# A change to a kernel

A Trainium2 kernel in raw Bass. Each change is traced through the code before it is run; then its result is given, and at the end why.

## The inputs

From the reference program:

~~~python
kernel_name = 'mk_adaln_ffn_d1_seqx_r8_1f7107'
~~~

The reference program's inputs, by name, type and shape:

~~~text
x: float32 [32, 32, 256]
itok_B_1_198: int32 [32]
L0_cond_weights: float32 [200, 32, 32]
L0_ffn_gate_w: float32 [256, 8]
L0_ffn_w1: float32 [8, 256, 1024]
L0_ffn_b1: float32 [8, 1024]
L0_ffn_w2: float32 [8, 1024, 256]
L0_ffn_b2: float32 [8, 256]
L0_ffn_wd: float32 [8, 256, 32]
L0_ffn_wu: float32 [8, 32, 256]
L0_ffn_sw1: float32 [256, 1024]
L0_ffn_sb1: float32 [1024]
L0_ffn_sw2: float32 [1024, 256]
L0_ffn_sb2: float32 [256]
L0_ffn_swd: float32 [256, 32]
L0_ffn_swu: float32 [32, 256]
~~~

## The kernel

This version passes the check below. Parts that the changes do not touch are left out, as marked.

~~~python
from contextlib import ExitStack
import concourse.bass as bass
from concourse import mybir
F32 = mybir.dt.float32
F32R = mybir.dt.float32r
BF16 = mybir.dt.bfloat16
I32 = mybir.dt.int32
U32 = mybir.dt.uint32
ALU = mybir.AluOpType
ACT = mybir.ActivationFunctionType
AX_X = mybir.AxisListType.X
P = 128
B, C, D = 32, 32, 256
T = B * C
NT = T // P
SPT = P // C
E, K = 8, 2
H = 4 * D
RANK = 32
CAP = int(T * 1.25 / E)
SLOTS = K * CAP
SHARED_SCALE = 0.2
KD = D // P
NF = H // P
HT = NF + 1
HALF = T // 2
HTILES = HALF // P
QUARTER = HALF // 2
QTILES = QUARTER // P
EARLY = HTILES + QTILES
LAST = E + 2
ROW = D + 4
VALUES = 5
ST = (SLOTS + P - 1) // P
ST_ROWS = [min(P, SLOTS - s * P) for s in range(ST)]
LEAST = K * T // E
TILES = [ST] * (E - 1) + [LEAST // P]
SCATTERS = sum(TILES)
CHUNKS = 4
WIDE = 2
FC = H // CHUNKS
FT = NF // CHUNKS
FEW = 2 * P + P // 4
STEP = P // 8
COUNT_AT = 4
MAP_AT = 2
TOKENS_AFTER = (3, 4, 5, 6)
ROWS_FROM = E // 2
STEPS_AT = (2, 4)
SIZES = [FEW - STEP * sum(r >= s for s in STEPS_AT) for r in range(E)]
WARM_UP = 4
WARM_ON = 20
TURN_D = C // 2
ON_ACT, ON_POOL = (3, 2), (1, 0)
OUT_OF_REACH = -1.0e30
PAST_END = float(1 << 20)
N_BIAS1, N_SBIAS1 = E * NF, NF
N_BIAS = N_BIAS1 + N_SBIAS1
LOW = 3 * RANK
LOW_GATE = LOW + 2 * E
def build(nc, x, itok, cond_w, gate_w, w1, b1, w2, b2, wd, wu, sw1, sb1, sw2, sb2, swd, swu, out, slot_rows, cond_rows):
    with ExitStack() as ctx:
        def sb(name, shape, dt=F32):
            return ctx.enter_context(nc.sbuf_tensor(name, shape, dt))
        def bank(name):
            return ctx.enter_context(nc.psum_tensor(name, [P, 512], F32))
        def sem(name):
            return ctx.enter_context(nc.semaphore(name))
# ... lines 69 to 73 left out
        before = sb("before", [P, P], BF16)
# ... lines 75 to 125 left out
        empty_row = sb("empty_row", [P, D])
        warm_act = sb("warm_act", [P, 1])
        x_in = sb("x_in", [P, NT, D])
        cond_g = sb("cond_g", [B, C * C])
        cond_diag = sb("cond_diag", [P, NT, P])
        token_row = sb("token_row", [P, NT, D])
        base = sb("base", [P, NT, D])
# ... lines 133 to 135 left out
        xs_h = sb("xs_h", [P, KD, SLOTS], F32R)
        xs_l = sb("xs_l", [P, KD, SLOTS], F32R)
# ... lines 138 to 144 left out
        wd_raw = sb("wd_raw", [P, KD, RANK])
        w2_raw = sb("w2_raw", [P, NF, D])
        wu_raw = sb("wu_raw", [P, D])
        w1_h = [sb(f"w1_h{i}", [P, KD, H], F32R) for i in range(2)]
        w1_l = [sb(f"w1_l{i}", [P, KD, H], F32R) for i in range(2)]
        wd_h = [sb(f"wd_h{i}", [P, KD, 3, RANK], F32R) for i in range(2)]
        wd_l = [sb(f"wd_l{i}", [P, KD, 3, RANK], F32R) for i in range(2)]
        w2_h = [sb(f"w2_h{i}", [P, NF, D], F32R) for i in range(2)]
        w2_l = [sb(f"w2_l{i}", [P, NF, D], F32R) for i in range(2)]
        wu_s = [sb(f"wu_s{i}", [P, D], F32R) for i in range(2)]
        gelu_f = sb("gelu_f", [P, 3, HALF])
# ... lines 156 to 158 left out
        hid_h = sb("hid_h", [P, NF, HALF], F32R)
        hid_l = sb("hid_l", [P, NF, HALF], F32R)
        low_s = sb("low_s", [P, HALF], F32R)
        low_last = xct_h[:, 0, 0:QUARTER]
        itok_in = sem("itok_in")
        x_loaded = [sem(f"x_loaded{h}") for h in range(2)]
        gate_in = sem("gate_in")
# ... lines 166 to 194 left out
        low_ready = sem("low_ready")
# ... lines 196 to 218 left out
        wd_hi = sem("wd_hi")
        wd_lo = sem("wd_lo")
        w2_hi = sem("w2_hi")
        w2_lo = sem("w2_lo")
        wu_hi = sem("wu_hi")
        wu_lo = sem("wu_lo")
        hid_made = sem("hid_made")
        hid_gelu = sem("hid_gelu")
        hid_split = sem("hid_split")
        low_last_gelu = sem("low_last_gelu")
# ... lines 229 to 235 left out
        slots_turned = sem("slots_turned")
        slots_hi = sem("slots_hi")
        slots_lo = sem("slots_lo")
# ... lines 239 to 242 left out
        out_v = out[0:T, :].rearrange("(t p) f -> p t f", p=P)
        spare_v = out[T:T + SLOTS, :].rearrange("(p j) f -> p j f", p=64)
        cond_v = cond_w.rearrange("s c d -> s (c d)")
        cond_dc = cond_g[:, :].rearrange("b (c d) -> b d c", c=C)
        diag_v = cond_t.rearrange("c (d t g) -> c g t d", d=C, g=SPT)
        sw1_v = sw1.rearrange("(k p) f -> p k f", p=P)
        swd_v = swd.rearrange("(k p) r -> p k r", p=P)
# ... lines 250 to 253 left out
        w2_v = w2.rearrange("e (t p) f -> e p t f", p=P)
        wd_v = wd.rearrange("e (k p) r -> e p k r", p=P)
        def hid_count(u, j):
            return u * HT + (j + 1) - (1 if u == LAST else 0)
        def diag_part(h, g):
            t = slice(h * HTILES, (h + 1) * HTILES)
            return cond_diag[g * C:(g + 1) * C, t, g * C:g * C + TURN_D], diag_v[:, g, t, 0:TURN_D]
        def spread_part(h, g):
            t = slice(h * HTILES, (h + 1) * HTILES)
            spread = y_ps[1][0:C, :].rearrange("c (d t g) -> c g t d", t=NT, g=SPT)
            return cond_diag[g * C:(g + 1) * C, t, g * C + TURN_D:(g + 1) * C], spread[:, g, t, :]
        def hid_before(v):
            return v * HT
        def wd_pair(v, par):
            if v > 0:
                return wd_h[par][:, :, :, :], wd_l[par][:, :, :, :]
            return [w[:, :, 0:LOW].rearrange("p k (g r) -> p k g r", g=3) for w in (low_gate_h, low_gate_l)]
        def made_count(u, j):
            if u == 1 and j == 0:
                return 2
            return hid_count(u, j) + (1 if u == 0 and j > 0 else 0)
        def hid_banks(u):
            if u == 0:
                six = [hid_ps[2], y_ps[1], y_ps[0], hid_ps[0], hid_ps[1], turn_ps[1]]
                return six + six[:HT - len(six)]
            if u == 1:
                return [row_ps] + [hid_ps[j % 3] for j in range(1, HT)]
            return turn_ps + hid_ps + turn_ps[:1] + hid_ps
        def hid_bank(u, j):
            return hid_banks(u)[j]
        def held_by(u, j):
            tiles = [i for i in range(1 if u == LAST else 0, j) if hid_banks(u)[i] is hid_banks(u)[j]]
            return tiles[-1] if tiles else None
        token_bank = [hid_bank(0, j) for j in TOKENS_AFTER]
        rows_bank = [y_ps[0], y_ps[1], row_ps]
        def rows_tiles(e):
            return [ST - 1] * (TILES[e] == ST) + list(range(ST - 1))
        TURNED_AT = 2
        def y_before(v):
            return EARLY + sum(KD if e < ROWS_FROM else TILES[e] for e in range(v - 2))
# ... lines 294 to 312 left out
            def load_second(v):
                sp.wait_ge(w2_lo, v * CHUNKS)
                sp.dma_start(w2_raw[:, :, :], w2_v[at_rank[v]] if v <= E else sw2_v).then_inc(w2_in, 16)
# ... lines 316 to 356 left out
        def _(pool):
# ... lines 358 to 361 left out
            pool.memset(ones[:, :], 1.0).then_inc(consts, 1)
            pool.wait_ge(itok_in, 16)
            pool.indirect_dma_start(
                out=cond_g[:, :], out_offset=None, in_=cond_v,
                in_offset=bass.IndirectOffsetOnAxis(ap=itok_col[:, 0:1].bitcast(U32), axis=0)).then_inc(cond_in, 16)
            pool.memset(empty_row[:, :], 0.0).then_inc(empty_made, 1)
            pool.iota(rank_of[:, :, :], pattern=[[0, NT], [-1, E]], base=E, channel_multiplier=0,
                      allow_small_or_imprecise_dtypes=True).then_inc(consts, 1)
            pool.wait_ge(consts, 2)
            pool.affine_select(out=before[:, :], in_=ones[:, :], compare_op=ALU.is_gt, fill=0.0, base=0,
# ... lines 372 to 384 left out
            pool.iota(row_of[:, :, :], pattern=[[1, E], [0, E]], base=0, channel_multiplier=0,
                      allow_small_or_imprecise_dtypes=True).then_inc(consts, 1)
            pool.iota(col_of[:, :, :], pattern=[[0, E], [1, E]], base=0, channel_multiplier=0,
                      allow_small_or_imprecise_dtypes=True).then_inc(consts, 1)
            def wd_hi_part(v, par):
                if v >= 2:
                    pool.wait_ge(hid_made, hid_before(v))
                pool.wait_ge(wd_in, 16 * (v + 1))
                pool.tensor_copy(wd_pair(v, par)[0], wd_raw[:, :, :].unsqueeze(2).to_broadcast(
                    [P, KD, 3, RANK])).then_inc(wd_hi, 1)
            def wu_hi_part(v, par):
                if v >= 2:
                    pool.wait_ge(y_made, y_before(v))
                pool.wait_ge(wu_in, 64 * (v + 1))
                pool.tensor_copy(wu_s[par][:, :], wu_raw[:, :]).then_inc(wu_hi, 1)
            def gather(e, par):
                if e >= 2:
                    pool.wait_ge(slots_turned, (e - 1) * KD)
                for s in range(TILES[e]):
                    n = ST_ROWS[s]
                    pool.indirect_dma_start(
                        out=slot_in[par][0:n, s, :], out_offset=None, in_=x_rows,
                        in_offset=bass.IndirectOffsetOnAxis(ap=slot_src[0:n, e, s:s + 1].bitcast(U32),
                                                            axis=0)).then_inc(slots_in[par], 16)
# ... lines 409 to 434 left out
            def rank(ins):
                ranks[0] += 1
                ins.then_inc(ranking, 1)
                pool.wait_ge(ranking, ranks[0])
# ... lines 439 to 470 left out
            def period(e, par):
                if e + 2 < E:
                    gather(e + 2, par)
                if e + 2 <= E:
                    wd_hi_part(e + 2, par)
                wu_hi_part(e + 2, par)
                if e == 1:
                    pool.wait_ge(base_out, 48)
                    pool.wait_ge(spare_out, 16)
                if e > 0:
                    combine(e - 1, 1 - par)
# ... lines 482 to 485 left out
        def _(act):
# ... lines 487 to 489 left out
            def w1_chunk(v, par, c, n=1):
                if c == 0:
                    act.wait_ge(w1_in, 16 * (v + 1))
                cols = slice(c * FC, (c + n) * FC)
                act.activation(w1_h[par][:, :, cols], w1_raw[:, :, cols], ACT.Copy).then_inc(w1_hi, n)
            def w2_chunk(v, par, c, n=1):
                if c == 0:
                    act.wait_ge(w2_in, 16 * (v + 1))
                    if v >= 2:
                        act.wait_ge(y_made, y_before(v))
                rows = slice(c * FT, (c + n) * FT)
                act.activation(w2_h[par][:, rows, :], w2_raw[:, rows, :], ACT.Copy).then_inc(w2_hi, n)
# ... lines 502 to 512 left out
            def xct_hi_half(h):
                for k in range(KD):
                    act.wait_ge(xct_made, h * KD + k + 1)
                    src = hid_ps[k] if h == 0 else turn_ps[k]
                    act.activation(xct_h[:, k, h * HALF:(h + 1) * HALF], src[:, :], ACT.Copy).then_inc(xct_hi, 1)
            def copy_rows(b):
                act.wait_ge(rows_made, b + 1)
                act.activation(token_row[:, 2 * b:2 * b + 2, :],
                               token_bank[b][:, :].rearrange("p (t f) -> p t f", t=2), ACT.Copy).then_inc(rows_copied, 1)
            def keep_xct(h):
                for k in range(KD):
                    act.wait_ge(xct_lo, h * KD + k + 1)
                    src = hid_ps[k] if h == 0 else turn_ps[k]
                    act.activation(xct_f[:, k, h * HALF:(h + 1) * HALF], src[:, :], ACT.Copy).then_inc(xct_kept, 1)
# ... lines 527 to 531 left out
            def gelu_tile(u, j, n, bias):
                act.wait_ge(hid_made, made_count(u, j))
                if u == 1 and j == 0:
                    act.wait_ge(y_made, HTILES)
                if u == 0 and j < 3:
                    pass
                else:
                    act.wait_ge(hid_split, hid_count(u, j) - 3)
                src = hid_bank(u, j)
                if j == 0:
                    act.activation(gelu_f[2 * RANK:3 * RANK, 0, 0:n], src[2 * RANK:3 * RANK, 0:n], ACT.Gelu)
                    act.activation(low_s[0:LOW, 0:n], src[0:LOW, 0:n], ACT.Gelu).then_inc(hid_gelu, 1)
                else:
                    act.activation(gelu_f[:, j % 3, 0:n], src[:, 0:n], ACT.Gelu, bias=bias(j - 1))
                    act.activation(hid_h[:, j - 1, 0:n], src[:, 0:n], ACT.Gelu, bias=bias(j - 1)).then_inc(hid_gelu, 1)
            def slots_hi_part():
                for k in range(KD):
                    act.activation(xs_h[:, k, :], turn_ps[k][:, 0:SLOTS], ACT.Copy).then_inc(slots_hi, 1)
            shared_bias = lambda f: bias_t[:, N_BIAS1 + f:N_BIAS1 + f + 1]
            for j in range(HT):
# ... lines 552 to 574 left out
            for c in range(CHUNKS):
                w2_chunk(1, 1, c)
                if c == 0:
                    act.wait_ge(slots_turned, KD)
                    slots_hi_part()
            def period(e, par):
                act.wait_ge(bias_sorted, min(e, 1) + 1)
                for j in range(HT):
                    gelu_tile(e + 2, j, SLOTS, lambda f: bias_s[:, e, f:f + 1])
                for c in range(0, CHUNKS, WIDE):
                    w1_chunk(e + 2, par, c, WIDE)
                    if c == 0 and e < E - 1:
                        act.wait_ge(slots_turned, e * KD + 2 * KD)
                        slots_hi_part()
                for c in range(0, CHUNKS, WIDE):
                    w2_chunk(e + 2, par, c, WIDE)
                for m in range(KD if e < ROWS_FROM else 0):
                    act.wait_ge(y_made, y_before(e + 2) + (m + 1))
                    act.activation(y_t[:, m, :], y_ps[m][:, 0:SLOTS], ACT.Copy).then_inc(y_copied, 1)
            for e in range(E):
                period(e, e % 2)
# ... lines 596 to 600 left out
        def _(dve):
# ... lines 602 to 604 left out
            dve.memset(less_high[:, :], 0.0)
            dve.memset(low_s[LOW:P, :].bitcast(F32), 0.0).then_inc(low_ready, 1)
            dve.wait_ge(low_ready, 1)
            dve.memset(less_high[RANK:2 * RANK, :], -1.0)
            dve.memset(less_high[LOW:LOW + 1, :], -1.0)
            dve.memset(low_s[LOW:LOW + 2, :].bitcast(F32), 1.0).then_inc(low_ready, 1)
            def w1_chunk(c, par, v, n=1):
                dve.wait_ge(w1_hi, v * CHUNKS + c + n)
                cols = slice(c * FC, (c + n) * FC)
                dve.tensor_tensor(w1_l[par][:, :, cols], w1_raw[:, :, cols], w1_h[par][:, :, cols].bitcast(F32),
                                  ALU.subtract).then_inc(w1_lo, n)
            def w2_chunk(c, par, v, n=1):
                dve.wait_ge(w2_hi, v * CHUNKS + c + n)
                rows = slice(c * FT, (c + n) * FT)
                dve.tensor_tensor(w2_l[par][:, rows, :], w2_raw[:, rows, :], w2_h[par][:, rows, :].bitcast(F32),
                                  ALU.subtract).then_inc(w2_lo, n)
            def wd_part(par, v):
                dve.wait_ge(wd_hi, v + 1)
                hi, lo = wd_pair(v, par)
                dve.tensor_tensor(lo, wd_raw[:, :, :].unsqueeze(2).to_broadcast([P, KD, 3, RANK]), hi.bitcast(F32),
                                  ALU.subtract).then_inc(wd_lo, 1)
            def wu_part(par, v):
                dve.wait_ge(wu_hi, v + 1)
                dve.wait_ge(low_ready, 2)
                dve.scalar_tensor_tensor(out=wu_s[par][:, :], in0=wu_s[par][:, :].bitcast(F32), scalar=less_high[:, 0:1],
                                         in1=wu_raw[:, :], op0=ALU.mult, op1=ALU.add).then_inc(wu_lo, 1)
            def split_tile(u, j, n):
                dve.wait_ge(hid_gelu, hid_count(u, j))
                if j == 0:
                    lo = slice(2 * RANK, 3 * RANK)
                    dve.tensor_tensor(low_s[lo, 0:n], gelu_f[lo, 0, 0:n], low_s[lo, 0:n].bitcast(F32),
                                      ALU.subtract).then_inc(hid_split, 1)
                else:
                    dve.tensor_tensor(hid_l[:, j - 1, 0:n], gelu_f[:, j % 3, 0:n], hid_h[:, j - 1, 0:n].bitcast(F32),
                                      ALU.subtract).then_inc(hid_split, 1)
            dve.wait_ge(cond_in, 16)
            dve.transpose(cond_t[:, 0:TURN_D * B], cond_dc[:, 0:TURN_D, :]).then_inc(cond_turned, 1)
            dve.wait_ge(cond_spread, 1)
            for h in range(2):
# ... lines 644 to 651 left out
            def xct_lo_half(h):
                for k in range(KD):
                    dve.wait_ge(xct_hi, h * KD + k + 1)
                    src = hid_ps[k] if h == 0 else turn_ps[k]
                    cols = slice(h * HALF, (h + 1) * HALF)
                    dve.tensor_tensor(xct_l[:, k, cols], src[:, :], xct_h[:, k, cols].bitcast(F32),
                                      ALU.subtract).then_inc(xct_lo, 1)
            def copy_scores(h):
                dve.wait_ge(hid_made, made_count(h, 0))
                dve.tensor_copy(scores[:, h * HALF:(h + 1) * HALF], hid_bank(h, 0)[LOW:LOW_GATE, :]).then_inc(scores_copied, 1)
# ... lines 662 to 669 left out
            def step(ins):
                steps[0] += 1
                ins.then_inc(route, 1)
                dve.wait_ge(route, steps[0])
            def over_e(ap):
                return ap.unsqueeze(2).to_broadcast([P, NT, E])
# ... lines 676 to 690 left out
            def centre():
                dve.tensor_tensor(expd[:, :, 0:E], logits[:, :, :], over_e(top[0][:, :]), ALU.subtract)
                dve.tensor_tensor(expd[:, :, E], top[1][:, :], top[0][:, :], ALU.subtract).then_inc(centred, 1)
            def make_values():
                dve.wait_ge(expd_made, 1)
                step(dve.tensor_reduce(denom[:, :], expd[:, :, 0:E], AX_X, ALU.add))
                step(dve.reciprocal(weight[:, :, 0], denom[:, :]))
                step(dve.tensor_tensor(weight[:, :, 1], expd[:, :, E], weight[:, :, 0], ALU.mult))
                step(dve.tensor_copy(values[:, :, :, 2], weight[:, :, :]))
                step(dve.tensor_tensor(weight_rest[:, :, :], weight[:, :, :], values[:, :, :, 2], ALU.subtract))
                step(dve.tensor_copy(values[:, :, :, 3], weight_rest[:, :, :]))
                step(dve.tensor_tensor(values[:, :, :, 4], weight_rest[:, :, :], values[:, :, :, 3], ALU.subtract))
# ... lines 703 to 721 left out
            def compare_places(k):
                dve.tensor_tensor(at_place[:, :, k, :], place_of[:, :, k:k + 1].to_broadcast([P, NT, P]),
                                  place_number[:, :].unsqueeze(1).to_broadcast([P, NT, P]),
                                  ALU.is_equal).then_inc(at_place_made, 1)
# ... lines 726 to 750 left out
            def sort_biases(ranks):
                n = ranks.stop - ranks.start
                dve.tensor_tensor(picks[:, ranks, :, :], bias_t[:, 0:N_BIAS1].rearrange("p (e f) -> p f e", e=E).unsqueeze(
                    1).to_broadcast([P, n, NF, E]), has_rank[:, ranks, :].unsqueeze(2).to_broadcast([P, n, NF, E]),
                    ALU.mult).then_inc(bias_picked, 1)
                dve.wait_ge(bias_picked, 1 + (ranks.start > 0))
                dve.tensor_reduce(bias_s[:, ranks, :], picks[:, ranks, :, :], AX_X, ALU.add).then_inc(bias_sorted, 1)
# ... lines 758 to 775 left out
            def shared_row(t):
                dve.wait_ge(y_made, t + 1)
                dve.scalar_tensor_tensor(out=base[:, t, :], in0=y_ps[t % 2][:, 0:D], scalar=SHARED_SCALE,
                                         in1=x_in[:, t, :], op0=ALU.mult, op1=ALU.add).then_inc(base_done, 1)
            def slots_lo_part(e):
                for k in range(KD):
                    dve.wait_ge(slots_hi, e * KD + (k + 1))
                    dve.tensor_tensor(xs_l[:, k, :], turn_ps[k][:, 0:SLOTS], xs_h[:, k, :].bitcast(F32),
                                      ALU.subtract).then_inc(slots_lo, 1)
# ... lines 785 to 794 left out
            def weigh_made(e):
                dve.wait_ge(combined, e * (16 * ST))
                dve.wait_ge(slots_sided, 1)
                for i, s in enumerate(rows_tiles(e)):
                    n = ST_ROWS[s]
                    dve.wait_ge(y_made, y_before(e + 2) + (i + 1))
                    dve.tensor_scalar(y_row[0:n, s, :], rows_bank[s][0:n, 0:D], slot_w[0:n, e, s:s + 1], None,
                                      ALU.mult).then_inc(y_weighted, 1)
# ... lines 803 to 845 left out
            def low_of_last():
                dve.wait_ge(low_last_gelu, 1)
                lo = slice(2 * RANK, LOW)
                dve.tensor_tensor(low_last[lo, :], base[lo, NT - 1, :], low_last[lo, :].bitcast(F32),
                                  ALU.subtract).then_inc(low_last_made, 1)
                dve.memset(low_last[LOW:P, :].bitcast(F32), 0.0).then_inc(low_ready, 1)
                dve.wait_ge(low_ready, 3)
                dve.memset(low_last[LOW:LOW + 2, :].bitcast(F32), 1.0).then_inc(low_last_made, 1)
            def period(e, par, rows=True):
                for j in range(HT):
                    split_tile(e + 2, j, SLOTS)
                    if e == 0 and 1 <= j < CHUNKS - 1:
                        w2_chunk(j + 1, 1, 1)
                    if e == 1 and j == HT - 1:
                        low_of_last()
                    if rows and j == 3:
                        if e - 1 < ROWS_FROM:
                            weigh_rows(e - 1, 1 - par)
                        else:
                            weigh_made(e - 1)
                    if rows and j == 2:
                        w2_chunk(CHUNKS - WIDE, 1 - par, e + 1, WIDE)
                for c in range(0, CHUNKS, WIDE):
                    w1_chunk(c, par, e + 2, WIDE)
                    if c == 0:
                        if e + 2 <= E:
                            wd_part(par, e + 2)
                        wu_part(par, e + 2)
                        if e < E - 1:
                            slots_lo_part(e + 1)
                if e == 0:
                    sort_biases(slice(1, E))
                w2_chunk(0, par, e + 2, WIDE)
            period(0, 0, rows=False)
            for e in range(1, E):
                period(e, e % 2)
            def last_row(t):
                dve.wait_ge(y_made, y_before(LAST) + (t - EARLY + 1))
                dve.wait_ge(sums_back, 16)
                for cols in [slice(0, D)] if t < NT - 1 else [slice(k * P, (k + 1) * P) for k in range(KD)]:
                    dve.scalar_tensor_tensor(out=base[:, t, cols], in0=y_ps[t % 2][:, cols], scalar=SHARED_SCALE,
                                             in1=base[:, t, cols], op0=ALU.mult, op1=ALU.add).then_inc(base_done, 1)
# ... lines 888 to 895 left out
        def _(pe):
            def three(out_ap, l_h, l_l, r_h, r_l, start, stop):
                pe.matmul(out_ap, l_h, r_h, start=start, stop=False)
                pe.matmul(out_ap, l_h, r_l, start=False, stop=False)
                return pe.matmul(out_ap, l_l, r_h, start=False, stop=stop)
# ... lines 901 to 924 left out
            def make_rows(b):
                pe.wait_ge(xct_kept, 2 * KD)
                pe.wait_ge(hid_gelu, hid_count(0, TOKENS_AFTER[b]))
                for t in (2 * b, 2 * b + 1):
                    for k in range(KD):
                        ins = pe.transpose(token_bank[b][:, (t % 2) * D + k * P:(t % 2) * D + (k + 1) * P],
                                           xct_f[:, k, t * P:(t + 1) * P], ident[:, :])
                ins.then_inc(rows_made, 1)
            def gate_tokens():
                pe.wait_ge(scores_copied, 2)
                pe.wait_ge(xct_kept, 1)
                for t in range(NT):
                    ins = pe.transpose(turn_ps[0][:, t * 2 * E:(t + 1) * 2 * E], scores[:, t * P:(t + 1) * P],
                                       ident[0:2 * E, 0:2 * E])
                ins.then_inc(logits_made, 1)
# ... lines 940 to 950 left out
            def hidden(u, j, par, v, x_h, x_l, cols, n):
                if j > 0 and (j - 1) % FT == 0:
                    pe.wait_ge(w1_lo, v * CHUNKS + ((j - 1) // FT + 1))
                if j == 0:
                    pe.wait_ge(wd_lo, v + 1)
                if u < 2 and j == 0:
                    pe.wait_ge(gate_lo, 1)
                    pe.wait_ge(xct_lo, (u + 1) * KD)
                elif held_by(u, j) is not None:
                    pe.wait_ge(hid_gelu, hid_count(u, held_by(u, j)))
                elif u == 1:
                    pe.wait_ge(hid_gelu, hid_count(0, HT - 1))
                m = P if j > 0 else LOW if u > 1 else LOW_GATE
                dst = hid_bank(u, j)[0:m, 0:n]
                for k in range(KD):
                    if j == 0 and u < 2:
                        l_h, l_l = low_gate_h[:, k, :], low_gate_l[:, k, :]
                    elif j == 0:
                        l_h, l_l = (w[:, k, :, :].rearrange("p g r -> p (g r)") for w in (wd_h[par], wd_l[par]))
                    else:
                        l_h, l_l = (w[:, k, (j - 1) * P:j * P] for w in (w1_h[par], w1_l[par]))
                    ins = three(dst, l_h, l_l, x_h[:, k, cols], x_l[:, k, cols], k == 0, k == KD - 1)
                ins.then_inc(hid_made, 1)
            def shared_out(h, t, midway=lambda: None):
                n = h * HTILES + t
                if t == 0:
                    pe.wait_ge(wu_lo, 1)
                    pe.wait_ge(hid_split, h * HT + 1)
                if n >= 2:
                    pe.wait_ge(base_done, n - 1)
                elif n == 0:
                    pe.wait_ge(hid_gelu, hid_count(0, HT - 1))
                dst = y_ps[n % 2][:, 0:D]
                cols = slice(t * P, (t + 1) * P)
                pe.matmul(dst, low_s[:, cols], wu_s[0][:, :], start=True, stop=False)
                for f in range(NF):
                    if n == 0 and f % FT == 0:
                        pe.wait_ge(w2_lo, f // FT + 1)
                    if f == NF // 2:
                        midway()
                    if t == 0:
                        pe.wait_ge(hid_split, h * HT + (f + 2))
                    ins = three(dst, hid_h[:, f, cols], hid_l[:, f, cols], w2_h[0][:, f, :], w2_l[0][:, f, :],
                                False, f == NF - 1)
                ins.then_inc(y_made, 1)
            def expert_out(e, m, par, size):
                v = e + 1
                if m == 0:
                    pe.wait_ge(w2_lo, v * CHUNKS + CHUNKS)
                    pe.wait_ge(wu_lo, v + 1)
                    if e == 0:
                        pe.wait_ge(base_done, EARLY)
                    else:
                        pe.wait_ge(y_weighted, e * ST)
                dst = y_ps[m][:, 0:size]
                cols = slice(m * P, (m + 1) * P)
                pe.wait_ge(hid_split, hid_count(e + 2, 0))
                pe.matmul(dst, wu_s[par][:, cols], low_s[:, 0:size], start=True, stop=False)
                for f in range(NF):
                    if m == 0:
                        pe.wait_ge(hid_split, hid_count(e + 2, f + 1))
                    ins = three(dst, w2_h[par][:, f, cols], w2_l[par][:, f, cols], hid_h[:, f, 0:size],
                                hid_l[:, f, 0:size], False, f == NF - 1)
                ins.then_inc(y_made, 1)
            def rows_out(e, par, size):
                v = e + 1
                pe.wait_ge(w2_lo, v * CHUNKS + CHUNKS)
                pe.wait_ge(wu_lo, v + 1)
                pe.wait_ge(y_weighted, e * ST)
                pe.wait_ge(hid_split, hid_count(e + 2, 0))
                tiles = [s for s in rows_tiles(e) if size > s * P]
                for s in tiles:
                    n = min(P, size - s * P)
                    dst = rows_bank[s][0:n, 0:D]
                    cols = slice(s * P, s * P + n)
                    pe.matmul(dst, low_s[:, cols], wu_s[par][:, :], start=True, stop=False)
                    for f in range(NF):
                        if s == tiles[0]:
                            pe.wait_ge(hid_split, hid_count(e + 2, f + 1))
                        ins = three(dst, hid_h[:, f, cols], hid_l[:, f, cols], w2_h[par][:, f, :], w2_l[par][:, f, :],
                                    False, f == NF - 1)
                    ins.then_inc(y_made, 1 + (TILES[e] - len(tiles) if s == tiles[0] else 0))
            def turn_slots(e, par, tiles):
                pe.wait_ge(slots_in[par], 16 * sum(TILES[par:e + 1:2]))
                if e == 0:
                    pe.wait_ge(consts, 12)
                    pe.wait_ge(slots_sided, 1)
                else:
                    pe.wait_ge(slots_lo, e * KD)
                for k in range(KD):
                    if e > 0:
                        pe.wait_ge(hid_gelu, hid_count(e + 1, max(j for j in range(HT) if hid_bank(e + 1, j) is turn_ps[k])))
                    for s in range(tiles):
                        ins = pe.transpose(turn_ps[k][:, s * P:(s + 1) * P], slot_in[par][:, s, k * P:(k + 1) * P],
                                           ident[:, :])
                    ins.then_inc(slots_turned, 1)
            def turn_results(e):
                pe.wait_ge(y_copied, e * KD + 1)
                if e > 0:
                    pe.wait_ge(y_weighted, e * ST)
                for m in range(KD):
                    if m > 0:
                        pe.wait_ge(y_copied, e * KD + (m + 1))
                    for s in range(ST):
                        n = ST_ROWS[s]
                        dst = (y_ps[0][0:n, m * P:(m + 1) * P] if s == 0
                               else row_ps[0:n, (s - 1) * D + m * P:(s - 1) * D + (m + 1) * P])
                        ins = pe.transpose(dst, y_t[:, m, s * P:s * P + n], ident[:, :])
                        if m == KD - 1:
                            ins.then_inc(y_turned, 1)
# ... lines 1061 to 1096 left out
            def last_quarter():
                for j in range(1, HT):
                    hidden(LAST, j, 1, E + 1, xct_h, xct_l, slice(HALF + QUARTER, T), QUARTER)
                pe.wait_ge(w2_lo, (E + 2) * CHUNKS)
                pe.wait_ge(wu_lo, E + 2)
                pe.wait_ge(y_weighted, SCATTERS)
                pe.wait_ge(low_last_made, 2)
                for t in range(QTILES):
                    dst = y_ps[(EARLY + t) % 2][:, 0:D]
                    cols = slice(t * P, (t + 1) * P)
                    pe.matmul(dst, low_last[:, cols], wu_s[1][:, :], start=True, stop=False)
                    for f in range(NF):
                        if t == 0:
                            pe.wait_ge(hid_split, hid_count(LAST, f + 1))
                        ins = three(dst, hid_h[:, f, cols], hid_l[:, f, cols], w2_h[1][:, f, :], w2_l[1][:, f, :],
                                    False, f == NF - 1)
                    ins.then_inc(y_made, 1)
            def experts(sizes):
                for e, size in enumerate(sizes):
                    other = (e + 1) % 2
                    pe.wait_ge(slots_lo, (e + 1) * KD)
                    for j in range(HT):
                        hidden(e + 2, j, other, e + 1, xs_h, xs_l, slice(0, size), size)
                        if 0 < e <= ROWS_FROM and j == TURNED_AT:
                            turn_results(e - 1)
                    if e < E - 1:
                        turn_slots(e + 1, other, (sizes[e + 1] + P - 1) // P)
                    if e < ROWS_FROM:
                        for m in range(KD):
                            expert_out(e, m, other, size)
                    else:
                        rows_out(e, other, size)
                last_quarter()
            pe.wait_ge(used_known, 1)
            most = pe.value_load(most_used[0:1, 0:1], min_val=0, max_val=SLOTS)
# ... lines 1132 to 1135 left out
_INS = ["x", "itok_B_1_198", "L0_cond_weights", "L0_ffn_gate_w", "L0_ffn_w1", "L0_ffn_b1", "L0_ffn_w2", "L0_ffn_b2",
        "L0_ffn_wd", "L0_ffn_wu", "L0_ffn_sw1", "L0_ffn_sb1", "L0_ffn_sw2", "L0_ffn_sb2", "L0_ffn_swd", "L0_ffn_swu"]
def kernel(**inputs):
# ... lines 1139 to 1143 left out
    for name in _INS:
        a = np.ascontiguousarray(inputs[name])
        arrays[f"in_{name}"] = a
        args.append(nc.dram_tensor(f"in_{name}", a.shape, mybir.dt.from_np(a.dtype), kind="ExternalInput").ap())
    out = nc.dram_tensor("out_rows", (T + SLOTS, D), F32, kind="ExternalOutput").ap()
    slot_rows = nc.dram_tensor("slot_rows", (E * SLOTS, ROW), F32, kind="Internal").ap()
    cond_rows = nc.dram_tensor("cond_rows", (B, C * C), F32, kind="Internal").ap()
# ... lines 1151 to 1154 left out
~~~

## The check

Each version is built for the chip and then run in the instruction-level simulator with its race detector on. The run must end, and the outputs must be finite and agree with the reference within bounds. A version can fail by a data race, a semaphore race, a deadlock, NaN or inf, wrong values, a read of memory that it has not written, or a refusal by the build. The simulator fills memory that was never written with NaN and refuses most reads of bytes that still belong to an earlier tile.

## Change 1, to the kernel above

~~~diff
--- before.py
+++ after.py
@@ -44,6 +44,7 @@
 STEP = P // 8
 COUNT_AT = 4
 MAP_AT = 2
+LOW_MIDWAY = 2
 TOKENS_AFTER = (3, 4, 5, 6)
 ROWS_FROM = E // 2
 STEPS_AT = (2, 4)
@@ -126,7 +127,7 @@
         empty_row = sb("empty_row", [P, D])
         warm_act = sb("warm_act", [P, 1])
         x_in = sb("x_in", [P, NT, D])
-        cond_g = sb("cond_g", [B, C * C])
+        cond_g = sb("cond_g", [P, C * C])
         cond_diag = sb("cond_diag", [P, NT, P])
         token_row = sb("token_row", [P, NT, D])
         base = sb("base", [P, NT, D])
@@ -147,8 +148,7 @@
         wu_raw = sb("wu_raw", [P, D])
         w1_h = [sb(f"w1_h{i}", [P, KD, H], F32R) for i in range(2)]
         w1_l = [sb(f"w1_l{i}", [P, KD, H], F32R) for i in range(2)]
-        wd_h = [sb(f"wd_h{i}", [P, KD, 3, RANK], F32R) for i in range(2)]
-        wd_l = [sb(f"wd_l{i}", [P, KD, 3, RANK], F32R) for i in range(2)]
+        wd_s = [sb(f"wd_s{i}", [P, KD, 4, RANK], F32R) for i in range(2)]
         w2_h = [sb(f"w2_h{i}", [P, NF, D], F32R) for i in range(2)]
         w2_l = [sb(f"w2_l{i}", [P, NF, D], F32R) for i in range(2)]
         wu_s = [sb(f"wu_s{i}", [P, D], F32R) for i in range(2)]
@@ -159,6 +159,10 @@
         hid_h = sb("hid_h", [P, NF, HALF], F32R)
         hid_l = sb("hid_l", [P, NF, HALF], F32R)
         low_s = sb("low_s", [P, HALF], F32R)
+        low_b = sb("low_b", [P, SLOTS], F32R)
+        low_f = cond_g[0:2 * RANK, 0:SLOTS]
+        low_g = cond_g[0:RANK, SLOTS:2 * SLOTS]
+        low_of = [low_b, low_s]
         low_last = xct_h[:, 0, 0:QUARTER]
         itok_in = sem("itok_in")
         x_loaded = [sem(f"x_loaded{h}") for h in range(2)]
@@ -222,6 +226,11 @@
         w2_lo = sem("w2_lo")
         wu_hi = sem("wu_hi")
         wu_lo = sem("wu_lo")
+        low_made = sem("low_made")
+        low_copied = sem("low_copied")
+        low_summed = sem("low_summed")
+        low_gelu = sem("low_gelu")
+        low_split = sem("low_split")
         hid_made = sem("hid_made")
         hid_gelu = sem("hid_gelu")
         hid_split = sem("hid_split")
@@ -243,7 +252,7 @@
         out_v = out[0:T, :].rearrange("(t p) f -> p t f", p=P)
         spare_v = out[T:T + SLOTS, :].rearrange("(p j) f -> p j f", p=64)
         cond_v = cond_w.rearrange("s c d -> s (c d)")
-        cond_dc = cond_g[:, :].rearrange("b (c d) -> b d c", c=C)
+        cond_dc = cond_g[0:B, :].rearrange("b (c d) -> b d c", c=C)
         diag_v = cond_t.rearrange("c (d t g) -> c g t d", d=C, g=SPT)
         sw1_v = sw1.rearrange("(k p) f -> p k f", p=P)
         swd_v = swd.rearrange("(k p) r -> p k r", p=P)
@@ -254,7 +263,7 @@
         w2_v = w2.rearrange("e (t p) f -> e p t f", p=P)
         wd_v = wd.rearrange("e (k p) r -> e p k r", p=P)
         def hid_count(u, j):
-            return u * HT + (j + 1) - (1 if u == LAST else 0)
+            return u * HT + (j + 1) if u < 2 else 2 * HT + (u - 2) * NF + j
         def diag_part(h, g):
             t = slice(h * HTILES, (h + 1) * HTILES)
             return cond_diag[g * C:(g + 1) * C, t, g * C:g * C + TURN_D], diag_v[:, g, t, 0:TURN_D]
@@ -262,12 +271,14 @@
             t = slice(h * HTILES, (h + 1) * HTILES)
             spread = y_ps[1][0:C, :].rearrange("c (d t g) -> c g t d", t=NT, g=SPT)
             return cond_diag[g * C:(g + 1) * C, t, g * C + TURN_D:(g + 1) * C], spread[:, g, t, :]
-        def hid_before(v):
-            return v * HT
         def wd_pair(v, par):
             if v > 0:
-                return wd_h[par][:, :, :, :], wd_l[par][:, :, :, :]
+                return wd_s[par][:, :, 0:2, :], wd_s[par][:, :, 2:4, :]
             return [w[:, :, 0:LOW].rearrange("p k (g r) -> p k g r", g=3) for w in (low_gate_h, low_gate_l)]
+        def wd_copies(v):
+            return wd_raw[:, :, :].unsqueeze(2).to_broadcast([P, KD, 2 if v > 0 else 3, RANK])
+        def gelu_at(u, j):
+            return gelu_f[:, (hid_count(u, j) - 1) % 3, :]
         def made_count(u, j):
             if u == 1 and j == 0:
                 return 2
@@ -282,7 +293,7 @@
         def hid_bank(u, j):
             return hid_banks(u)[j]
         def held_by(u, j):
-            tiles = [i for i in range(1 if u == LAST else 0, j) if hid_banks(u)[i] is hid_banks(u)[j]]
+            tiles = [i for i in range(1 if u > 1 else 0, j) if hid_banks(u)[i] is hid_banks(u)[j]]
             return tiles[-1] if tiles else None
         token_bank = [hid_bank(0, j) for j in TOKENS_AFTER]
         rows_bank = [y_ps[0], y_ps[1], row_ps]
@@ -362,7 +373,7 @@
             pool.memset(ones[:, :], 1.0).then_inc(consts, 1)
             pool.wait_ge(itok_in, 16)
             pool.indirect_dma_start(
-                out=cond_g[:, :], out_offset=None, in_=cond_v,
+                out=cond_g[0:B, :], out_offset=None, in_=cond_v,
                 in_offset=bass.IndirectOffsetOnAxis(ap=itok_col[:, 0:1].bitcast(U32), axis=0)).then_inc(cond_in, 16)
             pool.memset(empty_row[:, :], 0.0).then_inc(empty_made, 1)
             pool.iota(rank_of[:, :, :], pattern=[[0, NT], [-1, E]], base=E, channel_multiplier=0,
@@ -387,11 +398,10 @@
             pool.iota(col_of[:, :, :], pattern=[[0, E], [1, E]], base=0, channel_multiplier=0,
                       allow_small_or_imprecise_dtypes=True).then_inc(consts, 1)
             def wd_hi_part(v, par):
-                if v >= 2:
-                    pool.wait_ge(hid_made, hid_before(v))
+                if v > 2:
+                    pool.wait_ge(low_made, v - 2)
                 pool.wait_ge(wd_in, 16 * (v + 1))
-                pool.tensor_copy(wd_pair(v, par)[0], wd_raw[:, :, :].unsqueeze(2).to_broadcast(
-                    [P, KD, 3, RANK])).then_inc(wd_hi, 1)
+                pool.tensor_copy(wd_pair(v, par)[0], wd_copies(v)).then_inc(wd_hi, 1)
             def wu_hi_part(v, par):
                 if v >= 2:
                     pool.wait_ge(y_made, y_before(v))
@@ -542,8 +552,17 @@
                     act.activation(gelu_f[2 * RANK:3 * RANK, 0, 0:n], src[2 * RANK:3 * RANK, 0:n], ACT.Gelu)
                     act.activation(low_s[0:LOW, 0:n], src[0:LOW, 0:n], ACT.Gelu).then_inc(hid_gelu, 1)
                 else:
-                    act.activation(gelu_f[:, j % 3, 0:n], src[:, 0:n], ACT.Gelu, bias=bias(j - 1))
+                    act.activation(gelu_at(u, j)[:, 0:n], src[:, 0:n], ACT.Gelu, bias=bias(j - 1))
                     act.activation(hid_h[:, j - 1, 0:n], src[:, 0:n], ACT.Gelu, bias=bias(j - 1)).then_inc(hid_gelu, 1)
+            def low_copy(e):
+                act.wait_ge(low_made, e + 1)
+                if e > 0:
+                    act.wait_ge(low_split, e)
+                act.activation(low_f[:, :], hid_bank(e + 2, 0)[2 * RANK:4 * RANK, 0:SLOTS], ACT.Copy).then_inc(low_copied, 1)
+            def low_gelu_part(e):
+                act.wait_ge(low_summed, e + 1)
+                act.activation(low_of[e % 2][0:2 * RANK, 0:SLOTS], low_f[:, :], ACT.Gelu)
+                act.activation(low_g[:, :], low_f[0:RANK, :], ACT.Gelu).then_inc(low_gelu, 1)
             def slots_hi_part():
                 for k in range(KD):
                     act.activation(xs_h[:, k, :], turn_ps[k][:, 0:SLOTS], ACT.Copy).then_inc(slots_hi, 1)
@@ -579,15 +598,23 @@
                     slots_hi_part()
             def period(e, par):
                 act.wait_ge(bias_sorted, min(e, 1) + 1)
-                for j in range(HT):
+                if e == 0:
+                    low_copy(0)
+                for j in range(1, HT):
+                    if e == 0 and j == 2:
+                        low_gelu_part(0)
                     gelu_tile(e + 2, j, SLOTS, lambda f: bias_s[:, e, f:f + 1])
+                if e < E - 1:
+                    act.wait_ge(slots_turned, e * KD + 2 * KD)
+                    slots_hi_part()
                 for c in range(0, CHUNKS, WIDE):
                     w1_chunk(e + 2, par, c, WIDE)
-                    if c == 0 and e < E - 1:
-                        act.wait_ge(slots_turned, e * KD + 2 * KD)
-                        slots_hi_part()
-                for c in range(0, CHUNKS, WIDE):
-                    w2_chunk(e + 2, par, c, WIDE)
+                if e < E - 1:
+                    low_copy(e + 1)
+                w2_chunk(e + 2, par, 0, WIDE)
+                if e < E - 1:
+                    low_gelu_part(e + 1)
+                w2_chunk(e + 2, par, WIDE, WIDE)
                 for m in range(KD if e < ROWS_FROM else 0):
                     act.wait_ge(y_made, y_before(e + 2) + (m + 1))
                     act.activation(y_t[:, m, :], y_ps[m][:, 0:SLOTS], ACT.Copy).then_inc(y_copied, 1)
@@ -607,7 +634,10 @@
             dve.wait_ge(low_ready, 1)
             dve.memset(less_high[RANK:2 * RANK, :], -1.0)
             dve.memset(less_high[LOW:LOW + 1, :], -1.0)
+            dve.memset(low_b[LOW:P, :].bitcast(F32), 0.0).then_inc(low_ready, 1)
+            dve.wait_ge(low_ready, 2)
             dve.memset(low_s[LOW:LOW + 2, :].bitcast(F32), 1.0).then_inc(low_ready, 1)
+            dve.memset(low_b[LOW:LOW + 2, :].bitcast(F32), 1.0).then_inc(low_ready, 1)
             def w1_chunk(c, par, v, n=1):
                 dve.wait_ge(w1_hi, v * CHUNKS + c + n)
                 cols = slice(c * FC, (c + n) * FC)
@@ -621,11 +651,10 @@
             def wd_part(par, v):
                 dve.wait_ge(wd_hi, v + 1)
                 hi, lo = wd_pair(v, par)
-                dve.tensor_tensor(lo, wd_raw[:, :, :].unsqueeze(2).to_broadcast([P, KD, 3, RANK]), hi.bitcast(F32),
-                                  ALU.subtract).then_inc(wd_lo, 1)
+                dve.tensor_tensor(lo, wd_copies(v), hi.bitcast(F32), ALU.subtract).then_inc(wd_lo, 1)
             def wu_part(par, v):
                 dve.wait_ge(wu_hi, v + 1)
-                dve.wait_ge(low_ready, 2)
+                dve.wait_ge(low_ready, 4)
                 dve.scalar_tensor_tensor(out=wu_s[par][:, :], in0=wu_s[par][:, :].bitcast(F32), scalar=less_high[:, 0:1],
                                          in1=wu_raw[:, :], op0=ALU.mult, op1=ALU.add).then_inc(wu_lo, 1)
             def split_tile(u, j, n):
@@ -635,8 +664,17 @@
                     dve.tensor_tensor(low_s[lo, 0:n], gelu_f[lo, 0, 0:n], low_s[lo, 0:n].bitcast(F32),
                                       ALU.subtract).then_inc(hid_split, 1)
                 else:
-                    dve.tensor_tensor(hid_l[:, j - 1, 0:n], gelu_f[:, j % 3, 0:n], hid_h[:, j - 1, 0:n].bitcast(F32),
+                    dve.tensor_tensor(hid_l[:, j - 1, 0:n], gelu_at(u, j)[:, 0:n], hid_h[:, j - 1, 0:n].bitcast(F32),
                                       ALU.subtract).then_inc(hid_split, 1)
+            def low_sum(e):
+                dve.wait_ge(low_copied, e + 1)
+                dve.tensor_tensor(low_f[:, :], hid_bank(e + 2, 0)[0:2 * RANK, 0:SLOTS], low_f[:, :],
+                                  ALU.add).then_inc(low_summed, 1)
+            def low_lo(e):
+                dve.wait_ge(low_gelu, e + 1)
+                low = low_of[e % 2]
+                dve.tensor_tensor(low[2 * RANK:LOW, 0:SLOTS], low_g[:, :], low[0:RANK, 0:SLOTS].bitcast(F32),
+                                  ALU.subtract).then_inc(low_split, 1)
             dve.wait_ge(cond_in, 16)
             dve.transpose(cond_t[:, 0:TURN_D * B], cond_dc[:, 0:TURN_D, :]).then_inc(cond_turned, 1)
             dve.wait_ge(cond_spread, 1)
@@ -849,11 +887,15 @@
                 dve.tensor_tensor(low_last[lo, :], base[lo, NT - 1, :], low_last[lo, :].bitcast(F32),
                                   ALU.subtract).then_inc(low_last_made, 1)
                 dve.memset(low_last[LOW:P, :].bitcast(F32), 0.0).then_inc(low_ready, 1)
-                dve.wait_ge(low_ready, 3)
+                dve.wait_ge(low_ready, 5)
                 dve.memset(low_last[LOW:LOW + 2, :].bitcast(F32), 1.0).then_inc(low_last_made, 1)
             def period(e, par, rows=True):
-                for j in range(HT):
+                if e == 0:
+                    low_sum(0)
+                for j in range(1, HT):
                     split_tile(e + 2, j, SLOTS)
+                    if e == 0 and j == 1:
+                        low_lo(0)
                     if e == 0 and 1 <= j < CHUNKS - 1:
                         w2_chunk(j + 1, 1, 1)
                     if e == 1 and j == HT - 1:
@@ -865,17 +907,21 @@
                             weigh_made(e - 1)
                     if rows and j == 2:
                         w2_chunk(CHUNKS - WIDE, 1 - par, e + 1, WIDE)
+                if e < E - 1:
+                    slots_lo_part(e + 1)
                 for c in range(0, CHUNKS, WIDE):
                     w1_chunk(c, par, e + 2, WIDE)
                     if c == 0:
                         if e + 2 <= E:
                             wd_part(par, e + 2)
                         wu_part(par, e + 2)
-                        if e < E - 1:
-                            slots_lo_part(e + 1)
+                if e < E - 1:
+                    low_sum(e + 1)
                 if e == 0:
                     sort_biases(slice(1, E))
                 w2_chunk(0, par, e + 2, WIDE)
+                if e < E - 1:
+                    low_lo(e + 1)
             period(0, 0, rows=False)
             for e in range(1, E):
                 period(e, e % 2)
@@ -952,25 +998,34 @@
                 if j > 0 and (j - 1) % FT == 0:
                     pe.wait_ge(w1_lo, v * CHUNKS + ((j - 1) // FT + 1))
                 if j == 0:
-                    pe.wait_ge(wd_lo, v + 1)
-                if u < 2 and j == 0:
+                    pe.wait_ge(wd_lo, 1)
                     pe.wait_ge(gate_lo, 1)
                     pe.wait_ge(xct_lo, (u + 1) * KD)
                 elif held_by(u, j) is not None:
                     pe.wait_ge(hid_gelu, hid_count(u, held_by(u, j)))
                 elif u == 1:
                     pe.wait_ge(hid_gelu, hid_count(0, HT - 1))
-                m = P if j > 0 else LOW if u > 1 else LOW_GATE
+                elif 1 < u < LAST and hid_bank(u, j) is hid_bank(u, 0):
+                    pe.wait_ge(low_summed, u - 1)
+                m = P if j > 0 else LOW_GATE
                 dst = hid_bank(u, j)[0:m, 0:n]
                 for k in range(KD):
-                    if j == 0 and u < 2:
+                    if j == 0:
                         l_h, l_l = low_gate_h[:, k, :], low_gate_l[:, k, :]
-                    elif j == 0:
-                        l_h, l_l = (w[:, k, :, :].rearrange("p g r -> p (g r)") for w in (wd_h[par], wd_l[par]))
                     else:
                         l_h, l_l = (w[:, k, (j - 1) * P:j * P] for w in (w1_h[par], w1_l[par]))
                     ins = three(dst, l_h, l_l, x_h[:, k, cols], x_l[:, k, cols], k == 0, k == KD - 1)
                 ins.then_inc(hid_made, 1)
+            def low_tile(e, size):
+                par = (e + 1) % 2
+                pe.wait_ge(slots_lo, (e + 1) * KD)
+                pe.wait_ge(wd_lo, e + 2)
+                dst = hid_bank(e + 2, 0)[:, 0:size]
+                for k in range(KD):
+                    both = wd_s[par][:, k, :, :].rearrange("p g r -> p (g r)")
+                    pe.matmul(dst, both, xs_h[:, k, 0:size], start=(k == 0), stop=False)
+                    ins = pe.matmul(dst, both, xs_l[:, k, 0:size], start=False, stop=(k == KD - 1))
+                ins.then_inc(low_made, 1)
             def shared_out(h, t, midway=lambda: None):
                 n = h * HTILES + t
                 if t == 0:
@@ -993,7 +1048,7 @@
                     ins = three(dst, hid_h[:, f, cols], hid_l[:, f, cols], w2_h[0][:, f, :], w2_l[0][:, f, :],
                                 False, f == NF - 1)
                 ins.then_inc(y_made, 1)
-            def expert_out(e, m, par, size):
+            def expert_out(e, m, par, size, midway=lambda: None):
                 v = e + 1
                 if m == 0:
                     pe.wait_ge(w2_lo, v * CHUNKS + CHUNKS)
@@ -1004,27 +1059,31 @@
                         pe.wait_ge(y_weighted, e * ST)
                 dst = y_ps[m][:, 0:size]
                 cols = slice(m * P, (m + 1) * P)
-                pe.wait_ge(hid_split, hid_count(e + 2, 0))
-                pe.matmul(dst, wu_s[par][:, cols], low_s[:, 0:size], start=True, stop=False)
+                pe.wait_ge(low_split, e + 1)
+                pe.matmul(dst, wu_s[par][:, cols], low_of[e % 2][:, 0:size], start=True, stop=False)
                 for f in range(NF):
+                    if f == LOW_MIDWAY:
+                        midway()
                     if m == 0:
                         pe.wait_ge(hid_split, hid_count(e + 2, f + 1))
                     ins = three(dst, w2_h[par][:, f, cols], w2_l[par][:, f, cols], hid_h[:, f, 0:size],
                                 hid_l[:, f, 0:size], False, f == NF - 1)
                 ins.then_inc(y_made, 1)
-            def rows_out(e, par, size):
+            def rows_out(e, par, size, midway):
                 v = e + 1
                 pe.wait_ge(w2_lo, v * CHUNKS + CHUNKS)
                 pe.wait_ge(wu_lo, v + 1)
                 pe.wait_ge(y_weighted, e * ST)
-                pe.wait_ge(hid_split, hid_count(e + 2, 0))
+                pe.wait_ge(low_split, e + 1)
                 tiles = [s for s in rows_tiles(e) if size > s * P]
                 for s in tiles:
                     n = min(P, size - s * P)
                     dst = rows_bank[s][0:n, 0:D]
                     cols = slice(s * P, s * P + n)
-                    pe.matmul(dst, low_s[:, cols], wu_s[par][:, :], start=True, stop=False)
+                    pe.matmul(dst, low_of[e % 2][:, cols], wu_s[par][:, :], start=True, stop=False)
                     for f in range(NF):
+                        if s == tiles[-1] and f == LOW_MIDWAY:
+                            midway()
                         if s == tiles[0]:
                             pe.wait_ge(hid_split, hid_count(e + 2, f + 1))
                         ins = three(dst, hid_h[:, f, cols], hid_l[:, f, cols], w2_h[par][:, f, :], w2_l[par][:, f, :],
@@ -1114,18 +1173,20 @@
             def experts(sizes):
                 for e, size in enumerate(sizes):
                     other = (e + 1) % 2
-                    pe.wait_ge(slots_lo, (e + 1) * KD)
-                    for j in range(HT):
+                    if e == 0:
+                        low_tile(0, size)
+                    for j in range(1, HT):
                         hidden(e + 2, j, other, e + 1, xs_h, xs_l, slice(0, size), size)
                         if 0 < e <= ROWS_FROM and j == TURNED_AT:
                             turn_results(e - 1)
                     if e < E - 1:
                         turn_slots(e + 1, other, (sizes[e + 1] + P - 1) // P)
+                    ahead = (lambda: low_tile(e + 1, sizes[e + 1])) if e < E - 1 else (lambda: None)
                     if e < ROWS_FROM:
-                        for m in range(KD):
-                            expert_out(e, m, other, size)
+                        expert_out(e, 0, other, size)
+                        expert_out(e, 1, other, size, ahead)
                     else:
-                        rows_out(e, other, size)
+                        rows_out(e, other, size, ahead)
                 last_quarter()
             pe.wait_ge(used_known, 1)
             most = pe.value_load(most_used[0:1, 0:1], min_val=0, max_val=SLOTS)
~~~

### Trace

1. Hunks in order.
   - `LOW_MIDWAY = 2` is added.
   - `cond_g` becomes 128 partitions.
   - `wd_h`/`wd_l` merge into `wd_s` `[P, 2, 4, 32]`.
   - New `low_b` `[P, 320]`. `low_f` and `low_g` are views of `cond_g`. `low_of = [low_b, low_s]`.
   - Five semaphores: `low_made`, `low_copied`, `low_summed`, `low_gelu`, `low_split`.
   - `cond_dc` and the indirect DMA take `0:B`.
   - `hid_count` renumbers u ≥ 2. `hid_before` goes. `wd_pair`, `wd_copies`, `gelu_at`, `held_by` change.
   - Pool `wd_hi_part` waits on `low_made`.
   - ACT gets `low_copy` and `low_gelu_part`, and its period is reordered.
   - DVE gets the `low_b` memsets, `low_sum`, `low_lo`, new `low_ready` counts, and a reordered period.
   - PE `hidden` loses tile 0 for experts and gains a `low_summed` wait. `low_tile` is added and called midway in the output matmuls of the previous expert.

2. Constants: T=1024, CAP=160, SLOTS=320, HT=9, NF=8, ST=3, KD=2, LAST=10. SIZES are 288, 288, 272, 272, then 256.

3. Do the new counts match the increments? For u<2, `hid_made`, `hid_gelu` and `hid_split` each advance 9 per unit, to 18. Then 8 per expert: u=2, j=1 gives 19; u=9, j=8 gives 18+56+8=82; LAST, j=1 gives 83. The loops `for j in range(1, HT)` on PE, ACT and DVE give exactly 8. `made_count(2,1)` is 19. Counts agree.

4. Is a `gelu_f` slot reused too early? The slot is `(hid_count - 1) % 3` and the wait is `hid_split >= hid_count - 3`. Tile 19 uses slot 0, last used by tile 16, and waits for 16. Tile 27 (u=3, j=1) uses slot 2, last used by 24, and waits for 24. Units 0 and 1 still give `j % 3`, so row 0 of tile j=0 matches its literal slot 0. Closed.

5. Arithmetic of the low part. `wd_s` columns are hi, hi, lo, lo. `low_tile` multiplies all 128 columns by `xs_h` and `xs_l`, so PSUM rows 0:64 hold hi·x twice and 64:128 hold lo·x twice. `low_copy` moves 64:128 to `low_f`; `low_sum` adds rows 0:64. Both 32-row groups hold the full product. Gelu into `low[0:64]` gives the rounded part twice; `low_lo` writes `low_g - low[0:32]` to 64:96. `less_high` is -1 on 32:64, so `wu_s` is hi, lo, hi there: hi·hi + hi·lo + lo·hi. The result matches the old layout.

6. Operand legality. `low_copy` reads PSUM from partition 64 and writes SBUF from 0, 64 rows. `copy_scores` already shifts from 96 to 0, and no read crosses a row. `low_sum` has one PSUM input; the PSUM page of the Trainium skill permits VectorE at most one. `low_lo` has two SBUF inputs, both starting at partition 0, so the quadrant hang of the Trainium skill's VectorE page does not arise. F32R tiles get rounded writes from `activation`, `tensor_copy` and `tensor_tensor`; memsets go through `.bitcast(F32)`. `both` is contiguous, 128 columns; sizes stay at or below 320.

7. Space: `wd_s` takes 2·1024=2048 bytes against 4·768=3072. `low_b` adds 1280. `cond_g` grows only in partitions, which are reserved anyway. Net growth is 256 bytes per partition; the total cannot be formed with declarations left out.

8. Who writes `low_b` before PE reads it? DVE writes 96:128 zero, waits `low_ready` 2, writes ones on 96:98. Increments: `low_s` zero 1, `low_b` zero 2, ones 3 and 4. `wu_part` waits for 4 and PE waits `wu_lo`, so both are ordered. Rows 0:64 come from `low_gelu_part(0)`, rows 64:96 from `low_lo(0)`, covered by `low_split` 1. `low_last` zero is increment 5, matching `wait_ge(low_ready, 5)`.

9. Does `low_copy` read unwritten PSUM? It takes 320 columns while `low_tile` writes `size`. Columns 256:320 of `turn_ps[0]` were written by `turn_slots` with three tiles at e=0 (384 columns, all 128 rows), and by `hidden(..., 5)`. Stale values are finite; their products stay in columns no output matmul takes. Slot columns beyond 320 are not read.

10. Reuse of `cond_g`: is the condition data still needed at `low_copy(0)`? The printed reader is the DVE transpose into `cond_t`; its results feed `cond_diag`, then `xct`, scores and slots, ahead of `low_tile(0)`. `low_copy(0)` waits `low_made` 1. Other readers of `cond_g` lie in lines left out.

11. WAR on `low_f`, `low_g`, `low_of`. `low_copy(e)` waits `low_split >= e`, after ACT's gelu and DVE's read of `low_g` for e-1. `low_of[e%2]` is rewritten at e+2 after `low_made` e+3, which PE raises midway in expert e+1, after all matmuls of expert e; matmuls complete in program order by the Trainium skill's TensorE page. For e=1, `low_s` is free of the shared tiles by the same order. Closed.

12. Bank `turn_ps[0]` for `low_tile(e+1)`. It holds the turned slots; PE waits `slots_lo >= (e+2)*KD`, after both readers. ACT then reads rows 64:128 and only afterwards does DVE read rows 0:64, through `low_copied`. The next PE write is `hidden` j=5: `held_by` starts at 1, finds none, and the new branch waits `low_summed >= u-1`, which is e+1 for u=e+2. `turn_slots` later waits on gelu of j=5. Tile j=1 in `turn_ps[1]` relies on the `slots_lo` wait in the preceding `low_tile`, on the same queue. LAST j=5 follows tile (9,5), whose split `rows_out(7)` awaited. Does `low_tile`'s `start=True` spoil the open output group? That group sits in `y_ps` or `row_ps`, another bank, and the zero region is one bank.

13. `wd_s` reuse: v=3 overwrites `wd_s[1]` and waits `low_made` 1, raised by `low_tile(0)`, its reader. v=2 fills the fresh `wd_s[0]`. v=8 waits 6, raised by `low_tile(5)`, which used v=6. The DVE lo write follows `wd_hi`.

14. Deadlock at period e? PE midway in expert e needs `slots_lo` and `wd_lo >= e+3`. DVE does `slots_lo_part` right after the splits, then `w1_chunk` 0, `wd_part`, `wu_part`. ACT has issued `slots_hi_part` and both `w1_chunk`s before blocking on `low_made` e+2. Pool's `wd_hi_part(e+2)` waits `low_made >= e`, already met. `wu_hi_part(e+2)` waits for experts up to e-1. None needs the end of expert e.
   Then ACT copy, DVE sum, ACT `w2_chunk` 0 and `low_gelu_part`, DVE `w2_chunk` 0 and `low_lo`: consistent order. `w2_in` for e+2 needs `w2_lo` (e+2)·4, done at j==2. `w2_chunk` waits `y_before(e+2)`, past. For e=0: copy, sum, gelu tile 1, split tile 1, `low_gelu_part(0)`, `low_lo(0)`; no cycle.

15. Is `midway` called exactly once? In `expert_out` only m=1 gets `ahead`. In `rows_out`, size 256 gives tiles [0, 1], size 320 gives [2, 0, 1]; `tiles[-1]` is 1, once. At e=7 it does nothing. `low_made` reaches 8, `low_copy` runs for 0..7, `low_sum` and `low_lo` likewise. The lambda is called within its own iteration, so e is right.

16. `xs_h` overwrite: ACT waits `slots_turned` (e+2)·KD, raised after every `hidden` of expert e. The removed loop-head wait on `slots_lo` reappears in `low_tile`, ahead of each use.

17. Weighing: no fault found. Bodies of load_first, weigh_rows, combine and other parts are left out. The riskiest new access is `low_tile(e+1)` writing `turn_ps[0]` during expert e, closed by `pe.wait_ge(slots_lo, (e + 1) * KD)` before it and `pe.wait_ge(low_summed, u - 1)` before the next overwrite. What remains uncertain is the 256 bytes and unseen uses of `cond_g`. The forecast is a pass.

Verdict before the run: it passes the check (chance of passing: 87 in 100).

### Result

The version passed the check. It also gave the right result on a Trainium2 chip.

## Why change 1 passed

A near version failed with a data race:

~~~text
RaceCondition: Single-core race (core 0)
WRITE(cond_g) without proper synchronization with prior op READ(cond_g) which is Activation instruction #80, but this WRITE is only synchronized with Activation instructions through #77.
Prior Instruction I-803 : ACT Activation wait:S[low_summed]>=1 out=[dt.float32r@low_b_set:[[320, 64], [1, 320]]] in=[dt.float32@cond_g_set:[[1024, 64], [1, 320]], 0, 1, 0] func=ActivationFunctionType.Gelu 
Current Instruction I-804 : ACT Activation out=[dt.float32@cond_g_set:[[1024, 32], [1, 320]]] in=[dt.float32@cond_g_set:[[1024, 32], [1, 320]], 0, 1, 0] func=ActivationFunctionType.Gelu  update:S[low_gelu]++1
~~~

From that version to this one:

~~~diff
--- before.py
+++ after.py
@@ -162,4 +162,5 @@
         low_b = sb("low_b", [P, SLOTS], F32R)
         low_f = cond_g[0:2 * RANK, 0:SLOTS]
+        low_g = cond_g[0:RANK, SLOTS:2 * SLOTS]
         low_of = [low_b, low_s]
         low_last = xct_h[:, 0, 0:QUARTER]
@@ -562,5 +563,5 @@
                 act.wait_ge(low_summed, e + 1)
                 act.activation(low_of[e % 2][0:2 * RANK, 0:SLOTS], low_f[:, :], ACT.Gelu)
-                act.activation(low_f[0:RANK, :], low_f[0:RANK, :], ACT.Gelu).then_inc(low_gelu, 1)
+                act.activation(low_g[:, :], low_f[0:RANK, :], ACT.Gelu).then_inc(low_gelu, 1)
             def slots_hi_part():
                 for k in range(KD):
@@ -673,5 +674,5 @@
                 dve.wait_ge(low_gelu, e + 1)
                 low = low_of[e % 2]
-                dve.tensor_tensor(low[2 * RANK:LOW, 0:SLOTS], low_f[0:RANK, :], low[0:RANK, 0:SLOTS].bitcast(F32),
+                dve.tensor_tensor(low[2 * RANK:LOW, 0:SLOTS], low_g[:, :], low[0:RANK, 0:SLOTS].bitcast(F32),
                                   ALU.subtract).then_inc(low_split, 1)
             dve.wait_ge(cond_in, 16)
~~~

The place most easily broken is `low_gelu_part`. Its two ACT instructions stand next to each other with no wait between them, and both read `low_f`. In this version the second is `act.activation(low_g[:, :], low_f[0:RANK, :], ACT.Gelu)`, and `low_g = cond_g[0:RANK, SLOTS:2 * SLOTS]` covers columns 320 to 639, while `low_f` covers 0 to 319. The pair therefore only shares reads, and nothing has to order it.

In the near version the second gelu wrote `low_f[0:RANK, :]` in place. The message names the pair: I-803 reads `cond_g` over 64 rows by 320 columns, I-804 writes 32 rows by 320 columns of the same bytes, and that write is synchronized with Activation only through #77, while the reader is #80. The rule behind the message, for ScalarE: a write after an earlier instruction's read of the same bytes needs a wait or an explicit drain. The Trainium skill's PSUM page calls the ScalarE queue strict FIFO; the checker does not take that as ordering.

Across trips, `low_g` is rewritten only after `act.wait_ge(low_split, e)` in `low_copy(e)`, which follows DVE's read in `low_lo(e - 1)`. The bank is kept by `pe.wait_ge(slots_lo, (e + 1) * KD)` and `pe.wait_ge(low_summed, u - 1)`.

The trace in hindsight. The forecast was right. Steps 11 and 12 decide it with the waits on `low_split`, `slots_lo` and `low_summed`. Step 11 names `low_g` only across trips; the adjacent ACT pair inside `low_gelu_part`, where the near version broke, is never examined.

Step 9's "(384 columns, all 128 rows)" is right for `turn_slots(0)` if it is called with three tiles, as a size of 288 would give; that call is left out. Step 9 is false where it adds `hidden(..., 5)` as a writer of columns 256:320: that tile writes `0:size`, so at a size of 288 it stops at column 287. Step 14's "past" for `y_before(e+2)` holds only because `expert_out` and `rows_out` of earlier experts are done.

Step 10 rests on left-out readers of `cond_g`; the pass settles that doubt and the space doubt for the simulator and the build, and the chip run gave the right result.

To carry over. When a change puts two ACT instructions side by side on one scratch buffer, check whether the second writes bytes that the first reads; a separate destination removes the pair that the race detector would otherwise require a wait or an explicit drain for.
